# A change to a kernel

A Trainium2 kernel in raw Bass. Each change is traced through the code before it is run; then its result is given, and at the end why.

## The kernel

This version passes the check below. Parts that the changes do not touch are left out, as marked.

~~~python
from contextlib import ExitStack
import numpy as np
import concourse.bass as bass
from concourse import mybir
F32 = mybir.dt.float32
F32R = mybir.dt.float32r
ALU = mybir.AluOpType
ACT = mybir.ActivationFunctionType
AX = mybir.AxisListType
P = 128
C = 96
CB = C + 1
NI = 16
SIDE = 16
PIX = SIDE * SIDE
NT = NI * PIX // P
HALF = C // 2
KL, KS = 13, 3
GC = P // SIDE
NG = C // GC
NE, HID = 4, 4 * C
KC = HID // P
GT = 4
GW = GT * P
# ... lines 25 to 30 stand in the diff
    if isinstance(count, int) and count <= 0:
        return
    eng.wait_ge(sem, count)
class Chain:
    def __init__(self, eng, sem, start=0):
        self.eng, self.sem, self.start, self.n = eng, sem, start, 0
    def sync(self, ins):
        ins.then_inc(self.sem, 1)
        self.n += 1
        self.eng.wait_ge(self.sem, self.start + self.n)
def layernorm_stats(dve, chain, tiles, stats, mean, var, eps, rows=P):
    n = len(tiles)
    for j, tile in enumerate(tiles):
        last = dve.bn_stats(stats[0:rows, j, :], tile)
# ... lines 45 to 52 left out
def layernorm_apply(dve, chain, tiles, outs, stats, mean, rstd, rows=P):
    n = len(tiles)
    s = stats[0:rows, 0:n, :]
    chain.sync(dve.tensor_tensor(mean[0:rows, 0:n], s[:, :, 1], s[:, :, 4], ALU.add))
    chain.sync(dve.tensor_scalar(mean[0:rows, 0:n], mean[0:rows, 0:n], 0.5, None, ALU.mult))
    for j, (tile, out) in enumerate(zip(tiles, outs)):
        last = dve.tensor_scalar(out, tile, mean[0:rows, j:j + 1], rstd[0:rows, j:j + 1],
                                 ALU.subtract, ALU.mult)
    return last
# ... lines 62 to 64 left out
    def sb(self, name, shape, dtype=F32):
        return self.ctx.enter_context(self.nc.sbuf_tensor(f"{self.tag}_{name}", shape, dtype))
# ... lines 67 to 73 left out
def load_weights(sp, T, A):
    def moe_weights(n):
        for t, name in zip(T["moe"][n], ("w1", "w2", "gw", "b2")):
            sp.dma_start(t[tuple(slice(None) for _ in t.shape)], A[f"{name}_{n}"]).then_inc(T["moe_in"][n], 16)
    moe_weights(0)
    for name in LATE:
# ... lines 80 to 82 left out
        else:
            sp.dma_start(t[tuple(slice(None) for _ in t.shape)], A[name]).then_inc(T["late_in"], 16)
    moe_weights(1)
    moe_weights(2)
class WeightWork:
    def __init__(self, s, T, bank):
        self.T, self.bank = T, bank
        self.w1, self.w2 = T["l3_w1"], T["l3_w2"]
        self.w2f = self.w2[:, :, :].rearrange("p k c -> p (k c)")
        self.ones = s.sb("ones", [P, P])
# ... lines 93 to 98 left out
        return self.w2[:, k, 0:QG * (C // QG)].rearrange("p (g r) -> p g r", g=QG)
    def dve_sums(self, dve, chain):
        T, rs, mu = self.T, self.rs, self.mu
        dve.memset(self.ones[:, :], 1.0)
        dve.memset(rs[:, :, :], 0.0)
# ... lines 104 to 110 stand in the diff
        g1 = self.w1[0:C, 0:QG * (HID // QG)].rearrange("c (g r) -> c g r", g=QG)
        dve.tensor_reduce(rs[0:C, 0, :], g1, AX.X, ALU.add)
        for k in range(KC):
            chain.sync(dve.tensor_reduce(mu[:, 0, :], self.w2_groups(k), AX.X, ALU.add))
            chain.sync(dve.tensor_tensor(rs[:, 1, :], rs[:, 1, :], mu[:, 0, :], ALU.add))
# ... lines 116 to 145 left out
def l0_conv(nc, T, A):
    with ExitStack() as ctx:
        s = Scope(nc, ctx, "l0c")
        x0 = s.sb("x0", [P, NT, C])
        xn = s.sb("xn", [P, 2, C, SIDE])
# ... lines 151 to 161 left out
        stats = s.sb("stats", [P, NT, 6])
        mean = s.sb("mean", [P, NT])
        var = s.sb("var", [P, NT])
        rstd = s.sb("rstd", [P, NT])
# ... lines 166 to 175 left out
        dve_step, band_done, full_done, xn_done = (s.sem(n) for n in
# ... lines 177 to 181 left out
        FG = 3
# ... lines 183 to 185 left out
        def _(sp):
# ... lines 187 to 189 left out
            sp.dma_start(T["ident"][:, :], A["ident"]).then_inc(ident_in, 16)
# ... lines 191 to 193 left out
            for k in range(2):
                chans = slice(k * HALF, (k + 1) * HALF)
                sp.wait_ge(back_out, (k + 1) * NG // 2)
                rows = [T["scratch"][h * (NI // 2) * PIX:(h + 1) * (NI // 2) * PIX, chans] for h in range(2)]
# ... lines 198 to 200 left out
                for h in range(2):
                    sp.wait_ge(stored[k][h], 16)
                    sp.dma_start(backB[:, h * NT // 2:(h + 1) * NT // 2, chans],
                                 rows[h].rearrange("(t p) c -> p t c", p=P)).then_inc(reread[k][h], 16)
        @block.gpsimd
        def _(pool):
# ... lines 207 to 211 left out
            for h in range(2):
                half = slice(h * SIDE, (h + 1) * SIDE)
                pool.wait_ge(ln_var, h + 1)
                pool.tensor_tensor(rstd[:, half], var[:, half], mhalf[:, 0:SIDE], ALU.pow).then_inc(ln_rstd, 1)
        @block.scalar
        def _(act):
# ... lines 218 to 222 left out
            def fill(chunk):
                groups = slice(chunk * FG, (chunk + 1) * FG)
                rows = slice(chunk * FG * KL, (chunk + 1) * FG * KL)
# ... lines 226 to 231 left out
            for g2 in range(NG // 2):
                act.wait_ge(turned, g2 + 1)
                act.activation(xt[:, 2 * g2:2 * g2 + 2, :, :].rearrange("p g i r -> p (g i r)"), tp[g2 % 2][:, :],
                               ACT.Copy).then_inc(xt_done, 1)
            act.wait_ge(band_done, 2)
            fill(1)
            for g in range(NG):
# ... lines 239 to 241 left out
                act.activation(conv[:, g % 2, :], cp[g % 2][:, 0:PIX], ACT.Identity,
                               bias=shift[:, 0, g:g + 1]).then_inc(conv_out, 1)
# ... lines 244 to 247 left out
        def _(dve):
# ... lines 249 to 280 left out
            for h, half in enumerate(halves):
                dve.wait_ge(ln_rstd, h + 1)
                layernorm_apply(dve, chain, tiles[half], [xn[:, h, :, t] for t in range(SIDE)],
                                stats[:, half, :], mean[:, half], rstd[:, half]).then_inc(xn_done, 1)
# ... lines 285 to 303 left out
        def _(pe):
            ident = T["ident"]
            pe.wait_ge(ident_in, 16)
            pe.wait_ge(xn_done, 2)
# ... lines 308 to 343 left out
def moe(nc, T, A, layer):
    w1, w2, gw, b2 = T["moe"][layer]
    X, ident = T["X"], T["ident"]
    STEPS = NT // GT
    UPS = 4
    with ExitStack() as ctx:
# ... lines 350 to 352 left out
        xn = s.sb("xn", [P, GT, C])
        xt = s.sb("xt", [CB, 2, GW])
        xh = s.sb("xh", [CB, 2, GW], F32R)
        xl = s.sb("xl", [CB, 2, GW], F32R)
        hid = s.sb("hid", [P, NE * KC, GW])
        stats = s.sb("stats", [P, GT, 6])
        mean = s.sb("mean", [P, GT])
        var = s.sb("var", [P, GT])
        rstd = s.sb("rstd", [P, GT])
# ... lines 362 to 376 left out
        (consts, var_done, rstd_done, logit_done, exp_done, dve_step, xn_done, turned, xt_done, xl_done, w_high,
         w_low, gates_in, gates_read, up_done, hid_done, down_done, added) = (s.sem(n) for n in names)
# ... lines 379 to 388 left out
        def _(pool):
            pool.memset(mhalf[:, :], -0.5)
            pool.memset(euler[:, :], float(np.e)).then_inc(consts, 1)
            pool.wait_ge(consts, 1)
            pool.memset(xt[C:CB, :, :], 1.0).then_inc(consts, 1)
            pool.wait_ge(consts, 2)
            def rstd_of(g):
                pool.wait_ge(var_done, g + 1)
                pool.tensor_tensor(rstd[:, :], var[:, :], mhalf[:, :], ALU.pow).then_inc(rstd_done, 1)
# ... lines 398 to 405 left out
        def _(dve):
            STATS, APPLY, GATES = 4, 2, 15
            EACH = STATS + APPLY + GATES + 2 * NE
            def stats_of(g, chain):
                layernorm_stats(dve, chain, [X[:, GT * g + j, :] for j in range(GT)], stats, mean, var, 1e-5)
                dve.sem_inc(var_done, 1)
            def apply_of(g, chain):
                wait(dve, rstd_done, g + 1)
                wait(dve, turned, g)
                layernorm_apply(dve, chain, [X[:, GT * g + j, :] for j in range(GT)],
                                [xn[:, j, :] for j in range(GT)], stats, mean, rstd).then_inc(xn_done, 1)
# ... lines 417 to 485 left out
            for e in range(NE):
                dve.wait_ge(w_high, e + 1)
                dve.tensor_tensor(expert(w1l, e), expert(w1, e), expert(w1h, e).bitcast(F32), ALU.subtract
                                  ).then_inc(w_low, 1)
# ... lines 490 to 492 left out
            base = chain.n
            steps(dve, step)
        @block.scalar
        def _(act):
# ... lines 497 to 503 left out
            def turned_out(g, p):
                wait(act, turned, g + 1)
                act.activation(xh[0:C, p, :], tp[0:C, :], ACT.Copy)
                act.activation(xt[0:C, p, :], tp[0:C, :], ACT.Copy).then_inc(xt_done, 1)
            act.wait_ge(T["moe_in"][layer], 64)
            act.wait_ge(consts, 2)
            act.activation(xh[C:CB, :, :], xt[C:CB, :, :], ACT.Copy)
            act.activation(xl[C:CB, :, :], xt[C:CB, :, :], ACT.Copy, scale=0.0)
            act.activation(expert(w1h, 0), expert(w1, 0), ACT.Copy).then_inc(w_high, 1)
            turned_out(0, 0)
            for e in range(1, NE):
                act.activation(expert(w1h, e), expert(w1, e), ACT.Copy).then_inc(w_high, 1)
# ... lines 516 to 526 left out
        def _(pe):
            def turn(g):
                wait(pe, xn_done, g + 1)
# ... lines 530 to 540 left out
            def ups(g, p, e):
                if e == 0:
                    wait(pe, xl_done, g + 1)
                for k in range(KC):
                    n = e * KC + k
                    wait(pe, hid_done, NE * KC * g + n - UPS + 1)
                    bank = up[n % UPS][:, :]
                    pe.matmul(bank, w1h[:, n, :], xh[:, p, :], start=True, stop=False)
                    pe.matmul(bank, w1l[:, n, :], xh[:, p, :], start=False, stop=False)
                    pe.matmul(bank, w1h[:, n, :], xl[:, p, :], start=False, stop=True).then_inc(up_done, 1)
# ... lines 551 to 559 left out
            def step(g, p, last):
                for e in range(1, NE):
                    if isinstance(g, int) and g == 0:
                        wait(pe, w_low, e + 1)
# ... lines 564 to 575 left out
            pe.wait_ge(w_low, 1)
            ups(0, 0, 0)
            steps(pe, step)
def l1_attention(nc, T, A):
    X, ident = T["X"], T["ident"]
    H, NB = HEADS, NI
    VW, VWIDE = DH + 1, 2 * DH
    VROW = (H - 1) * VW + VWIDE
    with ExitStack() as ctx:
# ... lines 585 to 592 stand in the diff
        nmax = s.sb("nmax", [P, 2, 2 * H])
        nmh = s.sb("nmh", [2 * H, PIX], F32R)
        nms = s.sb("nms", [P, PIX], F32R)
        pt = s.sb("pt", [P, 2, 2 * PIX])
        rinv = s.sb("rinv", [P, 2 * H])
        ro = s.sb("ro", [P, 2, H * DH])
        rt = s.sb("rt", [C, 2, PIX])
        u = s.sb("u", [DS, PIX])
        y0 = s.sb("y0", [P, 2, 2 * C])
        y1 = s.sb("y1", [P, 2 * C])
        stats = s.sb("stats", [P, 2, 6])
        mean = s.sb("mean", [P, 2])
        var = s.sb("var", [P, 2])
        rstd = s.sb("rstd", [P, 2])
        mhalf = s.sb("mhalf", [P, 2])
        sc_ps = [s.psum(f"sc{i}", [P, 512]) for i in range(2)]
        st_ps = [s.psum(f"st{i}", [P, 512]) for i in range(2)]
# ... lines 610 to 616 stand in the diff
        S = {n: s.sem(n) for n in names}
        block = ctx.enter_context(nc.Block())
        def images(eng, body, tail=1):
            for b in range(3):
                body(b, b % 2)
            with eng.Fori(1, (NB - tail - 1) // 2) as i:
                body(2 * i + 1, 1)
                body(2 * i + 2, 0)
            for b in range(NB - tail, NB):
                body(b, b % 2)
        def is_last(b, n=1):
            return isinstance(b, int) and b >= NB - n
        def operand(kind, b_par, h):
            g, lo = h // 2, KS3 * (h % 2)
            unit, col = (kind, g * PIX) if g < 2 else (2, kind * PIX)
            return qk[lo:lo + KS3, b_par, unit, col:col + PIX]
        @block.gpsimd
        def _(pool):
            pool.memset(mhalf[:, :], -0.5).then_inc(S["consts"], 1)
            pool.wait_ge(S["consts"], 1)
            with pool.Fori(0, NB) as b:
                pool.wait_ge(S["var_done"], b + 1)
# ... lines 639 to 653 stand in the diff
                    wait(dve, S["nm_in"], b)
                dve.tensor_reduce(nmax[:, :, h], sc_ps[h % 2][:, :].rearrange("p (t m) -> p t m", t=2),
                                  AX.X, ALU.max, negate=True).then_inc(S["maxed"], 1)
            def maxima(b):
                wait(dve, S["maxed"], H * (b + 1))
                dve.tensor_scalar(nmax[:, :, H:2 * H], nmax[:, :, 0:H], 1.0, None, ALU.mult
                                  ).then_inc(S["max_done"], 1)
            def maxima_low(b):
                wait(dve, S["nm_high"], b + 1)
                wait(dve, S["st_in"], H * b)
                dve.scalar_tensor_tensor(out=nms[0:2 * H, :], in0=nmh[:, :].bitcast(F32), scalar=low[0:2 * H, 2:3],
                                         in1=m1[0:2 * H, 0:PIX], op0=ALU.mult, op1=ALU.add
                                         ).then_inc(S["nm_done"], 1)
            def unit_low(b, p, n):
# ... lines 668 to 674 stand in the diff
                    last = dve.scalar_tensor_tensor(out=qk[:, p, n, cols], in0=high[:, n, cols].bitcast(F32),
                                                    scalar=low[:, kind:kind + 1], in1=bank[:, cols],
                                                    op0=ALU.mult, op1=ALU.add)
                last.then_inc(S["unit_done"], 1)
            def norm_heads(b, p, chain):
                wait(dve, S["valued"], H * (b + 1))
                wait(dve, S["ht_in"], b)
                o = o_ps[p][:, 0:2 * H * VW].rearrange("p (h d) -> p h d", d=VW)
# ... lines 683 to 690 left out
            def wp_out(b):
                wait(dve, S["wp_in"], b + 1)
                dve.tensor_scalar(u[:, :], m2[0:DS, 0:PIX], sp_[:, 0:1], sp_[:, 1:2], ALU.mult, ALU.add
                                  ).then_inc(S["wp_done"], 1)
            def wo_out(b, p, chain):
                wait(dve, S["wo_in"], b + 1)
                wait(dve, S["x_done"], b + 1)
                chain.sync(dve.tensor_tensor(y1[:, :], m2[:, 0:2 * C], y0[:, p, :], ALU.add))
                x = X[:, bass.ds(2 * b, 2), :].rearrange("p t c -> p (t c)")
                dve.scalar_tensor_tensor(out=x, in0=y1[:, :], scalar=0.0, in1=x, op0=ALU.max, op1=ALU.add
# ... lines 701 to 707 stand in the diff
                else:
                    chain.sync(dve.tensor_scalar(rinv[:, :], rinv[:, :], 1.0, None, ALU.mult))
                if not is_last(b):
                    unit_low(b + 1, 1 - p, 0)
                    unit_low(b + 1, 1 - p, 1)
                if not is_last(b, 2):
                    ln_stats(b + 2, chain)
                if not is_last(b):
# ... lines 716 to 727 left out
                    wo_out(b - 1, 1 - p, chain)
                else:
                    chain.sync(dve.tensor_scalar(rinv[:, :], rinv[:, :], 1.0, None, ALU.mult))
                if not is_last(b):
# ... lines 732 to 744 stand in the diff
                unit_low(0, 0, n)
            ln_stats(1, chain)
            ln_apply(1, chain)
# ... lines 748 to 756 stand in the diff
        @block.scalar
# ... lines 758 to 769 stand in the diff
                act.activation(nmh[:, :], m1[0:2 * H, 0:PIX], ACT.Copy).then_inc(S["nm_high"], 1)
            def values_out(b, p):
                wait(act, S["v_in"], b + 1)
                wait(act, S["valued"], H * (b - 1))
                for m in range(2):
                    last = act.activation(vs[:, p, m, 0:H * VW].rearrange("p (h d) -> p h d", d=VW)[:, :, 0:DH],
                                          m2[:, m * H * DH:(m + 1) * H * DH].rearrange("p (h d) -> p h d", d=DH),
                                          ACT.Copy)
                last.then_inc(S["v_done"], 1)
            def residual_out(b, p):
                wait(act, S["x_in"], b + 1)
                wait(act, S["wo_done"], b - 1)
                act.activation(y0[:, p, :], m1[:, 0:2 * C], ACT.Copy).then_inc(S["x_done"], 1)
            def heads_out(b):
                wait(act, S["ht_in"], b + 1)
                wait(act, S["wp_in"], b)
                act.activation(rt[:, :, :].rearrange("p a n -> p (a n)"), m1[0:C, :], ACT.Copy
                               ).then_inc(S["ht_done"], 1)
            def exps(b, h):
                n = H * b + h
                wait(act, S["st_in"], n + 1)
                wait(act, S["valued"], n - 1)
# ... lines 792 to 799 stand in the diff
                exps(b, 0)
                if not is_last(b):
                    unit_high(b + 1, 1)
                exps(b, 1)
                if not is_last(b):
                    unit_high(b + 1, 2)
                exps(b, 2)
                if not is_last(b):
                    values_out(b + 1, 1 - p)
                if not first:
                    heads_out(b - 1)
                exps(b, 3)
                exps(b, 4)
# ... lines 813 to 824 stand in the diff
            def turn_tokens(b):
                wait(pe, S["xn_done"], b + 1)
# ... lines 827 to 856 stand in the diff
                if h == 0:
                    wait(pe, S["unit_done"], 3 * (b + 1))
                wait(pe, S["maxed"], H * b + h - 1)
                for t in range(2):
# ... lines 861 to 869 left out
            def turned_scores(b, p, h):
                if h == 0:
                    wait(pe, S["nm_done"], b + 1)
                wait(pe, S["exped"], H * b + h - 1)
# ... lines 874 to 878 left out
            def values(b, p, h):
                wait(pe, S["exped"], H * b + h + 1)
# ... lines 881 to 889 left out
            def turn_heads(b):
                wait(pe, S["ro_done"], b + 1)
                wait(pe, S["nm_done"], min(b + 2, NB) if isinstance(b, int) else b + 2)
                wait(pe, S["unit_done"], 3 * min(b + 3, NB) if isinstance(b, int) else 3 * (b + 3))
# ... lines 894 to 899 left out
            def mix_heads(b):
                wait(pe, S["ht_done"], b + 1)
                wait(pe, S["v_done"], min(b + 3, NB) if isinstance(b, int) else b + 3)
                wait(pe, S["wo_done"], b)
                for a in range(2):
                    last = pe.matmul(m2[0:DS, 0:PIX], wp[:, a, :], rt[:, a, :], start=(a == 0), stop=(a == 1))
                last.then_inc(S["wp_in"], 1)
            def mix_out(b):
                wait(pe, S["wp_done"], b + 1)
                for t in range(2):
                    last = pe.matmul(m2[:, t * C:(t + 1) * C], u[:, t * P:(t + 1) * P], wo[:, :], start=True,
                                     stop=True)
# ... lines 912 to 919 stand in the diff
                if not last:
                    unit(b + 1, 0)
                turned_scores(b, p, 0)
                if not last:
# ... lines 924 to 943 left out
                    scores(b + 1, 1 - p, 2)
                    scores(b + 1, 1 - p, 3)
                values(b, p, 3)
                if not first:
# ... lines 948 to 967 stand in the diff
            mix_out(NB - 1)
NH2, HC2 = 12, 32
KSIDE = SIDE // 2
KPIX = KSIDE * KSIDE
# ... lines 972 to 978 left out
def l2_sample(nc, T, A, R):
    X, ident = T["X"], T["ident"]
    Q, K, V = R["Q"], R["K"], R["V"]
    TAPS = KS * KS
    with ExitStack() as ctx:
        s = Scope(nc, ctx, "l2s")
        taps, bias, lnp, woff, ref, coord = (T[f"l2_{n}"] for n in ("taps", "bias", "lnp", "woff", "ref", "coord"))
        diag = s.sb("diag", [P, 3, TAPS, C])
        xn = s.sb("xn", [P, 2, C])
# ... lines 988 to 998 left out
        stats = s.sb("stats", [P, 2, 6])
        mean = s.sb("mean", [P, 2])
        var = s.sb("var", [P, 2])
        rstd = s.sb("rstd", [P, 2])
# ... lines 1003 to 1013 left out
        S = {n: s.sem(n) for n in names}
        block = ctx.enter_context(nc.Block())
        @block.gpsimd
        def _(pool):
# ... lines 1018 to 1020 left out
            pool.memset(mhalf[:, :], -0.5).then_inc(S["consts"], 1)
            pool.wait_ge(S["consts"], 1)
            pool.memset(diag[C:P, :, :, :], 0.0).then_inc(S["consts"], 1)
            pool.wait_ge(S["consts"], 2)
            def tokens_rstd(b):
                wait(pool, S["var_done"], b + 1)
                pool.tensor_tensor(rstd[:, :], var[:, :], mhalf[:, :], ALU.pow).then_inc(S["rstd_done"], 1)
# ... lines 1028 to 1036 left out
        STATS, APPLY, TAPS_A, TAPS_B = 4, 2, 4, 3
        EACH = TAPS_A + STATS + TAPS_B + APPLY
        def images(eng, body):
            body(0, 0, False)
            body(1, 1, False)
            body(2, 0, False)
            with eng.Fori(1, NI // 2 - 1) as i:
                body(2 * i + 1, 1, False)
                body(2 * i + 2, 0, False)
            body(NI - 1, 1, True)
        @block.vector
        def _(dve):
            def ln_stats(b, chain):
                layernorm_stats(dve, chain, [X[:, 2 * b + t, :] for t in range(2)], stats, mean, var, 1e-6)
                dve.sem_inc(S["var_done"], 1)
            def ln_apply(b, chain):
                wait(dve, S["rstd_done"], b + 1)
                wait(dve, S["turned"], b)
                layernorm_apply(dve, chain, [X[:, 2 * b + t, :] for t in range(2)], [xn[:, t, :] for t in range(2)],
                                stats, mean, rstd).then_inc(S["xn_done"], 1)
# ... lines 1057 to 1067 left out
            def body(b, p, last):
# ... lines 1069 to 1093 left out
                dve.tensor_tensor(pos[:, :, :], gp[:, 0:2 * KPIX].rearrange("p (a n) -> p a n", a=2), ref[:, :, :],
                                  ALU.add).then_inc(S["pos_out"], 1)
                assert chain.n == EACH + (0 if last else STATS + APPLY) - 0, chain.n
            dve.wait_ge(S["consts"], 1)
# ... lines 1098 to 1108 left out
        def _(act):
            def tokens_out(b, p):
                wait(act, S["turned"], b + 1)
                wait(act, S["k_in"], b - 1)
                wait(act, S["val_done"], b - 1)
                act.activation(xp[0:C, p, 1:SIDE + 1, 1:SIDE + 1],
                               tp[0:C, 0:PIX].rearrange("c (y x) -> c y x", x=SIDE), ACT.Copy
                               ).then_inc(S["xp_done"], 1)
            def first_tap(b, p):
                wait(act, S["xp_done"], b + 1)
                wait(act, S["vt_in"], b - 1)
                act.activation(val[:, p, :].rearrange("c (y x) -> c y x", x=SIDE), xp[0:C, p, 0:SIDE, 0:SIDE],
                               ACT.Identity, scale=taps[:, 3, 0:1], bias=bias[:, 3:4]).then_inc(S["tap_done"], 1)
            def sampled_out(b):
                wait(act, S["smp_in"], b + 1)
                act.activation(V[:, b, :], sp_[0:C, 0:KPIX], ACT.Copy).then_inc(S["smp_out"], 1)
            def body(b, p, last):
# ... lines 1126 to 1145 left out
                for k, comp in enumerate((0, 1, 1)):
                    ins = act.activation(dist[:, k, :], th[:, comp, :], ACT.Abs, scale=(SIDE - 1) / 2,
                                         bias=coord[:, k:k + 1])
# ... lines 1149 to 1153 left out
            act.wait_ge(S["consts"], 1)
# ... lines 1155 to 1159 left out
        def _(pe):
            def turn(b):
                wait(pe, S["xn_done"], b + 1)
# ... lines 1163 to 1187 left out
            def body(b, p, last):
# ... lines 1189 to 1196 left out
                pe.transpose(fp[:, 0:C], off[:, :], ident[0:C, 0:C]).then_inc(S["on_in"], 1)
# ... lines 1198 to 1202 left out
                pe.transpose(fp[0:C, 0:P], on[:, :], ident[:, :]).then_inc(S["og_in"], 1)
# ... lines 1204 to 1212 left out
            pe.wait_ge(S["consts"], 2)
# ... lines 1214 to 1216 left out
def l2_mix(nc, T, A, R):
    X, ident = T["X"], T["ident"]
    Q, K, V = R["Q"], R["K"], R["V"]
    with ExitStack() as ctx:
# ... lines 1221 to 1237 left out
        S = {n: s.sem(n) for n in names}
        block = ctx.enter_context(nc.Block())
        PARTS = [(g, j) for g in range(N3) for j in range(4)]
        def rows(t, g, j, n):
            return t[HC2 * j:HC2 * (j + 1), :, g, 0:n]
# ... lines 1243 to 1250 left out
        def _(dve):
# ... lines 1252 to 1288 left out
            for n in range(NT // GT):
                dve.wait_ge(S["y_in"], n + 1)
                x = X[:, GT * n:GT * (n + 1), :].rearrange("p t c -> p (t c)")
                dve.tensor_tensor(x, yp[n % 2][:, 0:GT * C], x, ALU.add).then_inc(S["y_out"], 1)
        @block.scalar
        def _(act):
# ... lines 1295 to 1297 left out
            def scores_out(b, p):
                wait(act, S["at_in"], b + 1)
                wait(act, S["o_in"], b - 1)
                act.activation(at[:, p, :], ap_[p][0:HG * KP, 0:N3 * QP], ACT.Copy).then_inc(S["at_out"], 1)
# ... lines 1302 to 1376 left out
TG = GI * PIX // P
QB, Q_EPS = 128.0, 1e-5
def l3_conv(nc, T, A):
    X, ident = T["X"], T["ident"]
    TAPS = KS * KS
    VW = INNER + INNER + C
    with ExitStack() as ctx:
        s = Scope(nc, ctx, "l3c")
        taps, bn, wq, wkv, wvt, wo, bo, mask = (T[f"l3_{n}"] for n in
# ... lines 1386 to 1389 left out
        ones = s.sb("ones", [P, P])
        xn = s.sb("xn", [P, 2, C])
# ... lines 1392 to 1404 left out
        stats = s.sb("stats", [P, 2, 6])
        mean = s.sb("mean", [P, 2])
        var = s.sb("var", [P, 2])
        rstd = s.sb("rstd", [P, 2])
# ... lines 1409 to 1415 left out
        S = {n: s.sem(n) for n in names}
        block = ctx.enter_context(nc.Block())
        def images(eng, body):
            body(0, 0, False)
            body(1, 1, False)
            body(2, 0, False)
            with eng.Fori(1, NI // 2 - 1) as i:
                body(2 * i + 1, 1, False)
                body(2 * i + 2, 0, False)
            body(NI - 1, 1, True)
        @block.gpsimd
        def _(pool):
            pool.memset(xp[:, :, :, :], 0.0)
            pool.memset(ones[:, :], 1.0)
            pool.memset(mhalf[:, :], -0.5).then_inc(S["consts"], 1)
            pool.wait_ge(S["consts"], 1)
            pool.memset(diag[C:P, :, :], 0.0).then_inc(S["consts"], 1)
            pool.wait_ge(S["consts"], 2)
            pool.wait_ge(S["v_eps"], 1)
            pool.tensor_tensor(inv[:, :], shift[:, :], mhalf[0:C, :], ALU.pow).then_inc(S["bn_pow"], 1)
            with pool.Fori(0, NI) as b:
                pool.wait_ge(S["var_done"], b + 1)
                pool.tensor_tensor(rstd[:, :], var[:, :], mhalf[:, :], ALU.pow).then_inc(S["rstd_done"], 1)
                pool.wait_ge(S["xn_done"], b + 1)
# ... lines 1440 to 1442 left out
        LAST = 3
        EACH = LAST + 6 + TAPS - 2
        @block.vector
        def _(dve):
            def ln_stats(b, chain):
                layernorm_stats(dve, chain, [X[:, 2 * b + t, :] for t in range(2)], stats, mean, var, 1e-6)
                dve.sem_inc(S["var_done"], 1)
            def ln_apply(b, chain):
                wait(dve, S["rstd_done"], b + 1)
                wait(dve, S["turned"], b)
                layernorm_apply(dve, chain, [X[:, 2 * b + t, :] for t in range(2)], [xn[:, t, :] for t in range(2)],
                                stats, mean, rstd).then_inc(S["xn_done"], 1)
# ... lines 1455 to 1469 left out
            def body(b, p, last):
# ... lines 1471 to 1516 left out
            base = chain.n
# ... lines 1518 to 1529 left out
        def _(act):
            def tokens_out(b, p):
                wait(act, S["turned"], b + 1)
                wait(act, S["yq_in"], b - 1)
                wait(act, S["ykv_done"], b - 1)
                act.activation(xp[0:C, p, 1:SIDE + 1, 1:SIDE + 1],
                               tp[0:C, 0:PIX].rearrange("c (y x) -> c y x", x=SIDE), ACT.Copy
                               ).then_inc(S["xp_done"], 1)
            def first_tap(b, p):
                wait(act, S["xp_done"], b + 1)
                wait(act, S["kv_in"], b)
                act.activation(ykv[:, :].rearrange("c (y x) -> c y x", x=SIDE), xp[0:C, p, 0:SIDE, 0:SIDE],
                               ACT.Identity, scale=taps[:, 1, 0:1], bias=shift[:, 1:2]).then_inc(S["tap_done"], 1)
            def queries_out(b):
                wait(act, S["yq_in"], b + 1)
                act.activation(yq[:, :], cp[0:C, 0:PIX], ACT.Identity, bias=shift[:, 0:1]).then_inc(S["yq_out"], 1)
                wait(act, S["q_in"], b + 1)
                act.activation(q[:, :], tp[:, 0:PIX], ACT.Copy).then_inc(S["q_out"], 1)
# ... lines 1548 to 1559 left out
            def body(b, p, last):
# ... lines 1561 to 1575 left out
        def _(pe):
            def turn(b):
                wait(pe, S["xn_done"], b + 1)
# ... lines 1579 to 1591 left out
            def queries(b):
                wait(pe, S["yq_out"], b + 1)
                pe.matmul(tp[:, 0:PIX], wq[:, :], yq[:, :], start=True, stop=True).then_inc(S["q_in"], 1)
# ... lines 1595 to 1631 left out
            def body(b, p, last):
# ... lines 1633 to 1649 left out
            pe.wait_ge(S["consts"], 2)
# ... lines 1651 to 1657 left out
            pe.matmul(pp[:, 0:1], ones[:, :], dtot[:, :], start=True, stop=True).then_inc(S["m0_in"], 1)
def l3_ffn(nc, T, A, out):
    X, ident = T["X"], T["ident"]
    TOKS = TG * P
    MS = 2 * KC
    UPS = 3
    with ExitStack() as ctx:
# ... lines 1665 to 1667 left out
        xn = s.sb("xn", [P, TG, C])
# ... lines 1669 to 1675 left out
        stats = s.sb("stats", [P, TG, 6])
        mean = s.sb("mean", [P, TG])
        var = s.sb("var", [P, TG])
        rstd = s.sb("rstd", [P, TG])
# ... lines 1680 to 1687 left out
        S = {n: s.sem(n) for n in names}
# ... lines 1689 to 1699 left out
        def _(pool):
            pool.memset(inv_qb[:, :], 1.0 / QB)
            pool.memset(mhalf[:, :], -0.5).then_inc(S["consts"], 1)
            pool.wait_ge(S["consts"], 1)
            with pool.Fori(0, QG) as g:
                pool.wait_ge(S["var_done"], g + 1)
                pool.tensor_tensor(rstd[:, :], var[:, :], mhalf[:, :], ALU.pow).then_inc(S["rstd_done"], 1)
        @block.vector
        def _(dve):
            def ln(g, chain):
                tiles = [X[:, TG * g + j, :] for j in range(TG)]
                layernorm_stats(dve, chain, tiles, stats, mean, var, 1e-5)
                dve.sem_inc(S["var_done"], 1)
                wait(dve, S["rstd_done"], g + 1)
                wait(dve, S["turned"], g)
                layernorm_apply(dve, chain, tiles, [xn[:, j, :] for j in range(TG)], stats, mean, rstd
                                ).then_inc(S["xn_done"], 1)
# ... lines 1717 to 1777 left out
        def _(act):
            def tokens_out(g):
                wait(act, S["turned"], g + 1)
                wait(act, S["up_in"], MS * g)
                act.activation(xt[0:C, 0:512], tp[0][0:C, :], ACT.Copy)
                act.activation(xt[0:C, 512:TOKS], tp[1][0:C, 0:TB], ACT.Copy).then_inc(S["xt_done"], 1)
# ... lines 1784 to 1801 left out
        def _(pe):
# ... lines 1803 to 1811 left out
            def turn(g):
                wait(pe, S["xn_done"], g + 1)
# ... lines 1814 to 1834 left out
            pe.wait_ge(S["consts"], 1)
# ... lines 1836 to 1849 left out
def build(nc, A, out, phases=PHASES, load_x=False):
    with ExitStack() as ctx:
        s = Scope(nc, ctx, "all")
        T = {"X": s.sb("X", [P, NT, C]), "ident": s.sb("ident", [P, P])}
        T["scratch"] = nc.dram_tensor("conv_scratch", [NT * P, C], F32).ap()
        T["moe"] = [(s.sb(f"w1_{n}", [CB, NE * KC, P]), s.sb(f"w2_{n}", [P, NE * KC, C]),
                     s.sb(f"gw_{n}", [CB, NE]), s.sb(f"b2_{n}", [P, NE, C])) for n in range(3)]
        for name in LATE:
            shape = list(A[name].shape)
# ... lines 1859 to 1861 left out
        if load_x:
            ld = s.sem("ld")
            with nc.Block() as block:
                @block.sync
                def _(sp):
                    sp.dma_start(T["ident"][:, :], A["ident"]).then_inc(ld, 16)
# ... lines 1868 to 1890 left out
        before = nc.snapshot_sems()
# ... lines 1892 to 1918 left out
def layouts(v):
# ... lines 1920 to 1922 left out
    A = {"x_tokens": tokens(x), "ident": np.eye(P, dtype=f)}
# ... lines 1924 to 1929 left out
        for xi in range(SIDE):
# ... lines 1931 to 1942 left out
    for n in range(3):
# ... lines 1944 to 1948 left out
        A[f"gw_{n}"] = np.concatenate([g("gate_w"), g("gate_b").reshape(1, -1)])
        A[f"b2_{n}"] = np.ascontiguousarray(np.broadcast_to(g("b2")[None], (P, NE, C)))
    def stacked(w):
        w = w.reshape(w.shape[:-1] + (SG, 2, 1, KD))
        out = np.zeros(w.shape[:-4] + (SG, 2, KS3 // KD, KD), f)
# ... lines 1954 to 1982 stand in the diff
    A["l2_taps"] = np.stack([c[f"w_{k}"].reshape(C, KS * KS) for k in kinds], axis=1)
    A["l2_bias"] = np.stack([c[f"b_{k}"] for k in kinds], axis=1)
    A["l2_lnp"] = np.stack([c["ln_g"], c["ln_b"]], axis=1)
    A["l2_woff"] = np.repeat(c["w_off2"][::-1].T[:, :, None], P, axis=2)
    line = (np.linspace(0.5, KSIDE - 0.5, KSIDE) / KSIDE * 2 - 1).astype(f)
    ref = np.stack([np.tile(line, KSIDE), np.repeat(line, KSIDE)])
    A["l2_ref"] = np.broadcast_to(ref[None], (P, 2, KPIX))
    px, py = np.arange(P) % SIDE, np.arange(P) // SIDE
# ... lines 1991 to 2010 left out
    A = {name: nc.dram_tensor(name, a.shape, F32, kind="ExternalInput").ap() for name, a in arrays.items()}
# ... lines 2012 to 2015 left out
~~~

## The check

Each version is built for the chip and then run in the instruction-level simulator with its race detector on. The run must end, and the outputs must be finite and agree with the reference within bounds. A version can fail by a data race, a semaphore race, a deadlock, NaN or inf, wrong values, a read of memory that it has not written, or a refusal by the build. The simulator fills memory that was never written with NaN and refuses most reads of bytes that still belong to an earlier tile.

## Change 1, to the kernel above

~~~diff
--- before.py
+++ after.py
@@ -25,6 +25,7 @@
 HEADS, KD, DH = 6, 16, 32
 DS = C // 4
 SG = HEADS // 2
+CT = C + DS
 KS3 = 4 * KD
 BN_EPS = 1e-5
 def wait(eng, sem, count):
@@ -104,7 +105,7 @@
         chain.sync(dve.memset(self.sg[:, :, :], 0.0))
         dve.wait_ge(T["late_in"], 16 * len(LATE))
         wqk, wv, wx, wo = T["l1_wqk"], T["l1_wv"], T["l1_wx"], T["l1_wo"]
-        dve.tensor_tensor(wqk[0:C, :, :, :], wqk[0:C, :, :, :], T["l1_sqk"][:, :, :, :], ALU.mult)
+        dve.tensor_tensor(wqk[:, :, :, :], wqk[:, :, :, :], T["l1_sqk"][:, :, :, :], ALU.mult)
         dve.tensor_tensor(wv[0:C, :], wv[0:C, :], T["l1_sv"][:, :], ALU.mult)
         dve.tensor_tensor(wx[0:C, :], wx[0:C, :], T["l1_so"][:, :], ALU.mult)
         dve.tensor_tensor(wo[:, :], wo[:, :], T["l1_so"][0:DS, :], ALU.mult)
@@ -585,8 +586,10 @@
         s = Scope(nc, ctx, "l1c")
         wqk, wv, wp, sp_, wo, wx, low, sel = (T[f"l1_{n}"] for n in ("wqk", "wv", "wp", "sp", "wo", "wx", "low", "sel"))
         selr = s.sb("selr", [P, H, P], F32R)
-        xn = s.sb("xn", [P, 2, C])
+        wh, wl = (s.sb(n, [P, 2, SG, P], F32R) for n in ("wh", "wl"))
+        xn = s.sb("xn", [P, 2, P])
         xi = s.sb("xi", [P, PIX])
+        xh, xs, xl = (s.sb(n, [P, PIX], F32R) for n in ("xh", "xs", "xl"))
         high = s.sb("high", [P, 3, 2 * PIX], F32R)
         qk = s.sb("qk", [P, 2, 3, 2 * PIX], F32R)
         vs = s.sb("vs", [P, 2, 2, VROW])
@@ -610,7 +613,7 @@
         o_ps = [s.psum(f"o{i}", [P, 512]) for i in range(2)]
         m1 = s.psum("m1", [P, 512])
         m2 = s.psum("m2", [P, 512])
-        names = ("consts", "ready", "var_done", "rstd_done", "dve_step", "xn_done", "tok_in", "xi_done",
+        names = ("consts", "ready", "w_high", "w_low", "x_high", "x_low", "var_done", "rstd_done", "dve_step", "xn_done", "tok_in", "xi_done",
                  "unit_in", "unit_high", "unit_done", "v_in", "v_done", "x_in", "x_done", "scored", "maxed",
                  "max_done", "nm_in", "nm_high", "nm_done", "st_in", "exped", "valued", "ro_done", "ht_in",
                  "ht_done", "wp_in", "wp_done", "wo_in", "wo_done")
@@ -639,15 +642,24 @@
                 pool.tensor_tensor(rstd[:, :], var[:, :], mhalf[:, :], ALU.pow).then_inc(S["rstd_done"], 1)
         @block.vector
         def _(dve):
-            EACH = 4 + 2 + 2
+            EACH = 5 + 2 + 2
             def ln_stats(b, chain):
                 layernorm_stats(dve, chain, [X[:, 2 * b + t, :] for t in range(2)], stats, mean, var, 1e-6)
                 dve.sem_inc(S["var_done"], 1)
             def ln_apply(b, chain):
                 wait(dve, S["rstd_done"], b + 1)
                 wait(dve, S["tok_in"], b)
-                layernorm_apply(dve, chain, [X[:, 2 * b + t, :] for t in range(2)], [xn[:, t, :] for t in range(2)],
-                                stats, mean, rstd).then_inc(S["xn_done"], 1)
+                chain.sync(layernorm_apply(dve, chain, [X[:, 2 * b + t, :] for t in range(2)],
+                                           [xn[:, t, 0:C] for t in range(2)], stats, mean, rstd))
+                dve.tensor_scalar(xn[:, :, C:CT], xn[:, :, C - DS:C], 1.0, None, ALU.mult
+                                  ).then_inc(S["xn_done"], 1)
+            def tokens_low(b):
+                wait(dve, S["x_high"], b + 1)
+                wait(dve, S["x_in"], b)
+                dve.scalar_tensor_tensor(out=xs[:, :], in0=xh[:, :].bitcast(F32), scalar=low[:, 3:4],
+                                         in1=m2[:, 0:PIX], op0=ALU.mult, op1=ALU.add)
+                dve.scalar_tensor_tensor(out=xl[:, :], in0=xh[:, :].bitcast(F32), scalar=-1.0,
+                                         in1=m2[:, 0:PIX], op0=ALU.mult, op1=ALU.add).then_inc(S["x_low"], 1)
             def row_max(b, h):
                 wait(dve, S["scored"], H * b + h + 1)
                 if h == 0:
@@ -668,7 +680,7 @@
                 wait(dve, S["unit_high"], 3 * b + n + 1)
                 if n == 0:
                     wait(dve, S["st_in"], H * (b - 1))
-                bank = (m1, m2, m1)[n]
+                bank = (m2, m1, m2)[n]
                 for c in range(2) if n == 2 else (slice(0, 2),):
                     cols = slice(c * PIX, (c + 1) * PIX) if n == 2 else slice(0, 2 * PIX)
                     kind = c if n == 2 else n
@@ -701,7 +713,7 @@
                                          ).then_inc(S["wo_done"], 1)
             def body(b, p):
                 first = isinstance(b, int) and b == 0
-                chain = Chain(dve, S["dve_step"], base + b * EACH - (6 if is_last(b) else 0))
+                chain = Chain(dve, S["dve_step"], base + b * EACH - (7 if is_last(b) else 0))
                 maxima_low(b)
                 if not first:
                     norm_heads(b - 1, 1 - p, chain)
@@ -732,13 +744,21 @@
                     row_max(b + 1, 4)
                     row_max(b + 1, 5)
                     maxima(b + 1)
+                if not is_last(b, 2):
+                    tokens_low(b + 2)
             dve.memset(rinv[:, :], 1.0)
             dve.memset(vs[:, :, :, :], 1.0)
             chain = Chain(dve, S["dve_step"])
-            chain.sync(dve.memset(xi[C:P, :], 0.0))
-            dve.memset(xi[C:CB, :], 1.0)
+            chain.sync(dve.memset(xn[:, :, CT:P], 0.0))
+            dve.memset(xn[:, :, CT:CT + 1], 1.0)
             ln_stats(0, chain)
+            dve.wait_ge(S["w_high"], 1)
+            dve.scalar_tensor_tensor(out=wl[:, :, :, :].rearrange("p a g n -> p (a g n)"),
+                                     in0=wh[:, :, :, :].rearrange("p a g n -> p (a g n)").bitcast(F32), scalar=-1.0,
+                                     in1=wqk[:, :, :, :].rearrange("p a g n -> p (a g n)"),
+                                     op0=ALU.mult, op1=ALU.add).then_inc(S["w_low"], 1)
             ln_apply(0, chain)
+            tokens_low(0)
             dve.tensor_copy(selr[:, :, :], sel[:, :, :])
             dve.tensor_copy(nms[:, :], sel[:, 0:2, :].rearrange("p h n -> p (h n)")).then_inc(S["ready"], 1)
             for n in range(3):
@@ -748,9 +768,10 @@
             for h in range(H):
                 row_max(0, h)
             maxima(0)
+            tokens_low(1)
             base = chain.n
             images(dve, body, tail=3)
-            last = Chain(dve, S["dve_step"], base + NB * EACH - 2 * 6)
+            last = Chain(dve, S["dve_step"], base + NB * EACH - 2 * 7)
             norm_heads(NB - 1, 1, last)
             wp_out(NB - 1)
             wo_out(NB - 1, 1, last)
@@ -758,12 +779,14 @@
         def _(act):
             def tokens_out(b):
                 wait(act, S["tok_in"], b + 1)
+                wait(act, S["x_low"], b)
+                act.activation(xh[:, :], m2[:, 0:PIX], ACT.Copy).then_inc(S["x_high"], 1)
                 wait(act, S["x_in"], b)
-                act.activation(xi[0:C, :], m2[0:C, 0:PIX], ACT.Copy).then_inc(S["xi_done"], 1)
+                act.activation(xi[:, :], m2[:, 0:PIX], ACT.Copy).then_inc(S["xi_done"], 1)
             def unit_high(b, n):
                 wait(act, S["unit_in"], 3 * b + n + 1)
                 wait(act, S["unit_done"], 3 * (b - 1) + n + 1)
-                act.activation(high[:, n, :], (m1, m2, m1)[n][:, :], ACT.Copy).then_inc(S["unit_high"], 1)
+                act.activation(high[:, n, :], (m2, m1, m2)[n][:, :], ACT.Copy).then_inc(S["unit_high"], 1)
             def maxima_high(b):
                 wait(act, S["nm_in"], b + 1)
                 wait(act, S["nm_done"], b)
@@ -792,8 +815,6 @@
                 act.activation(pt[:, h % 2, :], st_ps[h % 2][:, :], ACT.Exp).then_inc(S["exped"], 1)
             def body(b, p):
                 first = isinstance(b, int) and b == 0
-                if not is_last(b):
-                    tokens_out(b + 1)
                 maxima_high(b)
                 if not is_last(b):
                     unit_high(b + 1, 0)
@@ -813,12 +834,17 @@
                 exps(b, 5)
                 if not is_last(b):
                     residual_out(b + 1, 1 - p)
+                if not is_last(b, 2):
+                    tokens_out(b + 2)
+            act.activation(wh[:, :, :, :].rearrange("p a g n -> p (a g n)"),
+                           wqk[:, :, :, :].rearrange("p a g n -> p (a g n)"), ACT.Copy).then_inc(S["w_high"], 1)
             tokens_out(0)
             for n in range(3):
                 unit_high(0, n)
             values_out(0, 0)
             residual_out(0, 0)
-            images(act, body)
+            tokens_out(1)
+            images(act, body, tail=3)
             heads_out(NB - 1)
         @block.tensor
         def _(pe):
@@ -827,30 +853,35 @@
                 wait(pe, S["v_done"], b)
                 wait(pe, S["wo_done"], b - 2)
                 for t in range(2):
-                    last = pe.transpose(m2[0:C, t * P:(t + 1) * P], xn[:, t, :], ident[:, :])
+                    last = pe.transpose(m2[:, t * P:(t + 1) * P], xn[:, t, :], ident[:, :])
                 last.then_inc(S["tok_in"], 1)
             def unit(b, n):
                 if n == 0:
+                    wait(pe, S["w_low"], 1)
+                    wait(pe, S["x_low"], b + 1)
                     wait(pe, S["xi_done"], b + 1)
+                elif n == 1:
                     wait(pe, S["nm_done"], b)
                 else:
-                    wait(pe, S["unit_done"], 3 * b + (n + 1) // 2 - (n == 1))
+                    wait(pe, S["unit_done"], 3 * b + 1)
                 for c in range(2):
                     kind, g = ((0, c), (1, c), (c, 2))[n]
-                    last = pe.matmul((m1, m2, m1)[n][:, c * PIX:(c + 1) * PIX], wqk[:, kind, g, :], xi[:, :],
-                                     start=True, stop=True)
+                    passes = [(wh, xs), (wl, xs), (wh, xl)][0:2 + kind]
+                    for i, (w, x) in enumerate(passes):
+                        last = pe.matmul((m2, m1, m2)[n][:, c * PIX:(c + 1) * PIX], w[:, kind, g, :], x[:, :],
+                                         start=(i == 0), stop=(i == len(passes) - 1))
                 last.then_inc(S["unit_in"], 1)
             def value_tokens(b):
-                wait(pe, S["unit_done"], 3 * b + 2)
+                wait(pe, S["unit_done"], 3 * (b + 1))
                 for t in range(2):
-                    last = pe.matmul(m2[:, t * H * DH:(t + 1) * H * DH], xi[0:CB, t * P:(t + 1) * P], wv[:, :],
+                    last = pe.matmul(m2[:, t * H * DH:(t + 1) * H * DH], xi[0:CT + 1, t * P:(t + 1) * P], wv[:, :],
                                      start=True, stop=True)
                 last.then_inc(S["v_in"], 1)
             def residual(b):
                 wait(pe, S["unit_done"], 3 * (b + 1))
                 wait(pe, S["ht_done"], b - 1)
                 for t in range(2):
-                    last = pe.matmul(m1[:, t * C:(t + 1) * C], xi[0:CB, t * P:(t + 1) * P], wx[:, :],
+                    last = pe.matmul(m1[:, t * C:(t + 1) * C], xi[0:CT + 1, t * P:(t + 1) * P], wx[:, :],
                                      start=True, stop=True)
                 last.then_inc(S["x_in"], 1)
             def scores(b, p, h):
@@ -912,8 +943,6 @@
                 last.then_inc(S["wo_in"], 1)
             def body(b, p):
                 first, last = isinstance(b, int) and b == 0, is_last(b)
-                if not last:
-                    turn_tokens(b + 1)
                 if not first:
                     values(b - 1, 1 - p, H - 1)
                 turn_maxima(b)
@@ -948,20 +977,22 @@
                     mix_out(b - 1)
                 turned_scores(b, p, 5)
                 if not last:
+                    residual(b + 1)
                     scores(b + 1, 1 - p, 4)
                     scores(b + 1, 1 - p, 5)
+                if not is_last(b, 2):
+                    turn_tokens(b + 2)
                 values(b, p, 4)
-                if not last:
-                    residual(b + 1)
             turn_tokens(0)
             for n in range(3):
                 unit(0, n)
             value_tokens(0)
             residual(0)
+            turn_tokens(1)
             for h in range(H):
                 scores(0, 0, h)
             pe.wait_ge(S["ready"], 1)
-            images(pe, body)
+            images(pe, body, tail=3)
             values(NB - 1, 1, H - 1)
             turn_heads(NB - 1)
             mix_heads(NB - 1)
@@ -1954,29 +1985,31 @@
         out[..., 0:3, :] = w
         return out.reshape(w.shape[:-4] + (SG, P))
     c = {k[8:]: a for k, a in v.items() if k.startswith("L1_conv_")}
-    wq = np.zeros((CB, HEADS * KD), f)
-    wq[C - DS:C] = c["Wq"].T
-    wq[C] = c["q_bias"]
-    wk = np.concatenate([c["Wk"].T, c["k_bias"][None]])
-    A["l1_wqk"] = np.zeros((P, 2, SG, P), f)
-    A["l1_wqk"][0:CB] = stacked(np.stack([wq, wk], axis=1))
-    A["l1_sqk"] = np.broadcast_to(stacked(np.stack([c["q_scale"], c["k_scale"]]))[None], (C, 2, SG, P))
-    low = np.zeros((P, 3), f)
+    def rows(w, bias):
+        out = np.zeros((P, w.shape[1]), f)
+        out[C - len(w):C] = w
+        out[CT] = bias
+        return out
+    wq, wk = rows(c["Wq"].T, c["q_bias"]), rows(c["Wk"].T, c["k_bias"])
+    wq[C:CT] = wq[C - DS:C]
+    A["l1_wqk"] = stacked(np.stack([wq, wk], axis=1))
+    scale = np.ones((P, 2, HEADS * KD), f)
+    scale[0:CT] = np.stack([c["q_scale"], c["k_scale"]])
+    A["l1_sqk"] = stacked(scale)
+    low = np.zeros((P, 4), f)
     low[np.arange(P) // KD % 4 == 1, 0] = -1
     low[np.arange(P) // KD % 4 == 2, 1] = -1
     low[HEADS:2 * HEADS, 2] = -1
+    low[C:CT, 3] = -1
     A["l1_low"] = low
     A["l1_sel"] = np.zeros((P, HEADS, P), f)
     A["l1_sel"][0:2 * HEADS] = np.tile(np.eye(HEADS, dtype=f), (2, 1))[:, :, None]
-    A["l1_wv"] = np.concatenate([c["Wv"].T, c["v_bias"][None]])
+    A["l1_wv"] = rows(c["Wv"].T, c["v_bias"])[0:CT + 1]
     A["l1_sv"] = np.broadcast_to(c["v_scale"][None], (C, HEADS * DH))
     A["l1_wp"] = np.transpose(c["Wp"].T.reshape(2, C, DS), (1, 0, 2))
     A["l1_sp"] = np.stack([c["p_scale"], c["p_bias"]], axis=1)
     A["l1_wo"] = c["Wo"].T
-    wx = np.zeros((CB, C), f)
-    wx[C - DS:C] = c["Wo"].T
-    wx[C] = c["o_bias"]
-    A["l1_wx"] = wx
+    A["l1_wx"] = rows(c["Wo"].T, c["o_bias"])[0:CT + 1]
     A["l1_so"] = np.broadcast_to(c["o_scale"][None], (C, C))
     c = {k[8:]: a for k, a in v.items() if k.startswith("L2_conv_")}
     kinds = ("q", "k", "off1", "v")
~~~

### Trace

1. The diff, in order.
- `CT = 120`.
- `wqk *= l1_sqk` now runs over 128 rows.
- New SBUF tiles `wh`, `wl`, `xh`, `xs`, `xl`; `xn` widened to 128 columns.
- Four semaphores: `w_high`, `w_low`, `x_high`, `x_low`.
- `EACH` goes from 8 to 9, and `ln_apply` gains a sync and a copy.
- New `tokens_low`; the unit banks become `(m2, m1, m2)`.
- `tokens_out` reads `m2` twice.
- `turn_tokens`, `tokens_out` and `residual` move; tails become 3.
- Host layouts use `rows`, `low` has 4 columns, and the bias row is 120.

2. Do the host shapes and the arithmetic agree? `rows` places `Wq.T` (24 rows) at 72:96, the bias at 120, and `wq[C:CT]` repeats 72:96. `scale` is [128, 2, 96], is 1 on row 120, and stacks to [128, 2, 3, 128], matching `wqk`. `xs` is the rounded token on rows 0:96 (`low[:,3]` = 0) and the remainder on rows 96:120 (-1). For q, `wh·xs + wl·xs` covers the high part and the remainder. For k, rows 96:120 have zero weight and the third pass `wh·xl` adds the remainder. Row 120 gives 1 in `xs` and 0 in `xl`. `wv` and `wx` have 121 rows, matching `xi[0:CT + 1]`. The values hold.

3. Is every new byte written before its read? `xn` columns 0:96 come from the apply, 96:120 from the copy, 120:128 from the memset, with column 120 then set to 1. The transpose fills all 128 rows of `m2`, so `xi`, `xh`, `xs` and `xl` are full. `wh` is written by ScalarE from all of `wqk`; `wl` waits for `w_high` 1 and `unit` waits for `w_low` 1. The copy reads 72:96 after `chain.sync(layernorm_apply(...))`. No unwritten byte is met. The named growth is 6144 + 3072 + 256 = 9472 bytes; the total cannot be formed with the late tensors' shapes left out.

4. Do the chain counts match? The statistics give 4 syncs, the apply 2 plus 1, and the other two steps 1 each, so 4+3+2 = 9 = `5 + 2 + 2`. Images 14 and 15 omit the LN part, 7 each. Image 15 starts at base+15·9-7, and the final chain at base+16·9-14. The counts agree.

5. Do the loops cover the images? With tail 3: bodies 0, 1, 2, then `Fori(1, 6)` gives 3 to 12, then 13, 14, 15 with parities 1, 0, 1. Body 12 turns image 14 and body 13 turns 15. Bodies 14 and 15 skip it on all three engines. This closes.

6. Can the moved waits form a cycle? In the prologue, `turn_tokens(1)` needs `xn_done` 2 and `v_done` 1; both come from prologue work depending only on image 0. `tokens_out(1)` needs `x_in` 1 from `residual(0)`. In body 5, `turn_tokens(7)` needs `xn_done` 8, `v_done` 7 and `wo_done` 5, all supplied by earlier work of body 5. ScalarE reaches `tokens_out(7)` after `exps(5, 5)`, which needs `valued` 34, that is `values(5, 3)`, issued before the turn. VectorE's `tokens_low(7)` needs `x_high` 8 and `x_in` 7. No instruction in the chain waits for `values(5, 4)`, so no cycle appears.

7. Are the PSUM rewrites guarded? `m2` goes from tokens to unit 0 (`x_low`, `xi_done`), to unit 2 (`unit_done` 3b+1), to values (`unit_done` 3b+3), to head mixing (`v_done`), and back to tokens (`wo_done`). Unit 1 takes `m1` after `nm_done` b. `residual(b+1)` waits for the units and for `ht_done` b. The three-pass groups are sequential within the bank: c=0 has stopped before c=1 starts, and a start clears bits, not data. What `turn_maxima` waits for stands in left-out lines.

8. Are the SBUF reuses guarded? `xh` for image b is rewritten after `x_low` b. `xs` and `xl` are rewritten after `x_in` b, an increment of the residual matmul that follows all units of image b-1; the Trainium skill states that MATMULs complete in program order. `xi` keeps its `x_in` wait. These close.

9. Who reads bank `m2` between `tok_in` and `unit(b, 0)`? ScalarE runs `act.activation(xh[:, :], m2[:, 0:PIX], ACT.Copy).then_inc(S["x_high"], 1)`, waits for `x_in` b, then runs `act.activation(xi[:, :], m2[:, 0:PIX], ACT.Copy)`. VectorE runs `tokens_low` after `x_high` b+1 and `x_in` b, reading `m2[:, 0:PIX]` twice. Does anything put the `xi` read before those reads? `xi_done` is waited for only by TensorE in `unit`. `x_low` b+1 holds only the next `xh` write. The wait `x_in` b is the same on both sides, so it releases both together.

10. First trip, b=0: `x_in` 0 is skipped. When the `xh` copy completes, `x_high` becomes 1; ScalarE's next instruction is the `xi` read of `m2` partitions 0 to 127. VectorE, if past `ln_apply(0)`, starts its read of the same bytes. `ln_apply(0)` was needed for the transpose, so VectorE is already waiting at `tokens_low(0)`. Middle trip b=7 has the same pair with `x_in` 7 met. The overlap is thus expected, not rare.

11. Is a pair of reads harmless? By bytes nothing is modified, so it is no ordinary data race. The Trainium skill's PSUM page, however, says ScalarE-read against VectorE-read on one bank and quadrant raises the collision error and returns wrong data, at the same or different columns. The neighbouring pairs are ordered: `unit_low` waits for `unit_high`, after ScalarE's only read of that unit, and `maxima_low` waits for `nm_high` in the same way. The new pair has a second ScalarE read after the signalling one.

12. Weighing: layouts, counts, slots and waits close. The remaining fault is the unordered ScalarE and VectorE access to bank `m2` in `tokens_out` and `tokens_low`, met at image 0. The forecast is a PSUM bank conflict reported as a race; the doubt is whether the detector counts two reads.

Verdict before the run: it fails with a data race (chance of passing: 46 in 100).

### Result

The version failed with a data race.

~~~text
PsumBankConflict: PSUM bank conflict (core 0): DVE READ(l1c_m2) and the earlier Activation READ(l1c_m2) both use PSUM bank 7, partitions 0-31, and nothing orders them: the earlier instruction is Activation instruction #178 and engine DVE is only synchronized with Activation instructions through #177.
Prior Instruction I-2932 : ACT Activation out=[dt.float32@l1c_xi_set:[[256, 128], [1, 256]]] in=[dt.float32@l1c_m2_set:[[512, 128], [1, 256]], 0, 1, 0] func=ActivationFunctionType.Copy  update:S[l1c_xi_done]++1
Current Instruction I-2275 : DVE TensorScalarPtr wait:S[l1c_x_high]>=1 out=[dt.float32r@l1c_xs_set:[[256, 128], [1, 256]]] in=[dt.float32@l1c_xh_set:[[256, 128], [1, 256]], dt.float32@all_l1_low_set+3:[[4, 128], [1, 1]], dt.float32@l1c_m2_set:[[512, 128], [1, 256]]] op0=AluOpType.mult reverse0=False op1=AluOpType.add reverse1=False apply_transpose=False is_tensor_scalar_addr=False is_scalar_tensor_tensor=True is_tensor_tensor_scan=False negate_second_output=False 
~~~

## Trying a fix

Steps 9 to 11 found this: Activation #178 is the `xi` copy that raises `xi_done`, while the DVE read waits only for `x_high` 1, which vouches through #177. The repair can make `tokens_low` wait for ScalarE's second read; the existing `xi_done` count does that.

~~~diff
--- before.py
+++ after.py
@@ -656,4 +656,5 @@
             def tokens_low(b):
                 wait(dve, S["x_high"], b + 1)
+                wait(dve, S["xi_done"], b + 1)
                 wait(dve, S["x_in"], b)
                 dve.scalar_tensor_tensor(out=xs[:, :], in0=xh[:, :].bitcast(F32), scalar=low[:, 3:4],
~~~

Both VectorE reads of `m2` now follow both ScalarE reads. No cycle arises: the `xi` copy waits for `x_in` b, which `tokens_low` already awaits. The next `xi_done` increment stands behind `x_low` b+1, so it follows the new wait. Chain counts and space are unchanged. The run stopped at image 0, so a fault in the moved turns or left-out `m1` waits could still show; that risk is modest. Chance of passing: 82 in 100.

The patched version passed the check.

The run confirms the cure in the simulator, not on a chip: all the moved waits, counts and values passed with it. The added `xi_done` wait gives up only the overlap that is not allowed. It also makes the `x_high` and `x_in` waits of `tokens_low`, and TensorE's `xi_done` wait in `unit`, redundant. Moving the `x_high` increment to the `xi` copy in place of the `xi_done` increment, with TensorE's `xi_done` wait in `unit` taken out, would be another place to mend; that version was not run.

## Why change 1 failed

The deciding rule comes from the Trainium skill's PSUM page: two engines must not be in one bank and quadrant at once, two reads included. Before the change ScalarE read the token bank once and VectorE did not read it in that step, so no such pair existed.

A chip could return wrong values: that page reports such overlaps, measured on trn2, as a collision error in which the colliding reads mostly get wrong data. This kernel on a chip: not run.

The trace in hindsight. Steps 9 and 10 decided it, and both hold in their conclusion. One sentence of step 9 is false: `x_low` b+1 does not hold only the next `xh` write, since TensorE's `unit(b, 0)` also waits for it. That wait does not order the two reads, so the conclusion stands. Step 6 is also too narrow where it says that `xn_done` 2 depends only on image 0: `ln_apply(1)` needs the statistics of image 1, which the prologue supplies with `ln_stats(1, chain)`, so no cycle follows.

The doubt in step 12, whether the detector counts two reads, is settled: it does. Step 7 left the wait of `turn_maxima` to lines left out, and step 4's one sync in the head normalisation also rests partly on left-out lines. The patched version, which keeps both parts, supports them in the simulator only.

To carry over. When two engines access one PSUM bank in the same quadrant, check that something orders each access of the one against each access of the other, two reads included. A signal raised by the first of two reads does not cover the second.
